# A change to a kernel

A Trainium2 kernel in raw Bass. Each change is traced through the code before it is run; then its result is given, and at the end why.

## The inputs

From the reference program:

~~~python
kernel_name = 'mk_decoder_postln_d2_seqx_r4_4b9cbd'
~~~

The reference program's inputs, by name, type and shape:

~~~text
x: float32 [8, 256, 256]
ctx_768: float32 [8, 77, 192]
L0_attn_Wq: float32 [256, 256]
L0_attn_Wk: float32 [256, 256]
L0_attn_Wv: float32 [256, 512]
L0_attn_Wg: float32 [256, 512]
L0_attn_gk_w1: float32 [256, 16]
L0_attn_gk_w2: float32 [16, 256]
L0_attn_gk_b2: float32 [256]
L0_attn_g_norm_w: float32 [128]
L0_attn_Wo: float32 [512, 256]
L0_xattn_Wq: float32 [256, 256]
L0_xattn_bq: float32 [256]
L0_xattn_Wkv: float32 [512, 192]
L0_xattn_bkv: float32 [512]
L0_xattn_Wo: float32 [256, 256]
L0_xattn_bo: float32 [256]
L0_ffn_Wg: float32 [256, 8]
L0_ffn_W1: float32 [8, 256, 512]
L0_ffn_W2: float32 [8, 256, 512]
L0_ffn_W3: float32 [8, 512, 256]
L1_attn_Wq: float32 [256, 256]
L1_attn_bq: float32 [256]
L1_attn_Wk: float32 [256, 256]
L1_attn_bk: float32 [256]
L1_attn_Wv: float32 [256, 256]
L1_attn_bv: float32 [256]
L1_attn_Wo: float32 [256, 256]
L1_attn_bo: float32 [256]
L1_xattn_Wq: float32 [256, 256]
L1_xattn_bq: float32 [256]
L1_xattn_Wk: float32 [192, 256]
L1_xattn_bk: float32 [256]
L1_xattn_Wv: float32 [192, 256]
L1_xattn_bv: float32 [256]
L1_xattn_Wo: float32 [256, 256]
L1_xattn_bo: float32 [256]
L1_ffn_gate_w: float32 [8, 256]
L1_ffn_w1: float32 [8, 256, 256]
L1_ffn_b1: float32 [8, 256]
L1_ffn_w2: float32 [8, 256, 256]
L1_ffn_b2: float32 [8, 256]
~~~

## The kernel

This version passes the check below. Parts that the changes do not touch are left out, as marked.

~~~python
from contextlib import ExitStack
import numpy as np
import concourse.bass as bass
from concourse import mybir
F32 = mybir.dt.float32
F32R = mybir.dt.float32r
I32 = mybir.dt.int32
BF16 = mybir.dt.bfloat16
ALU = mybir.AluOpType
ACT = mybir.ActivationFunctionType
AX = mybir.AxisListType
P = 128
B, L, D = 8, 256, 256
NT = L // P
KC = D // P
TILES = B * NT
PAIRS = B // 2
# ... lines 18 to 23 left out
H, DH = 16, 16
HC = P // (2 * DH)
QC = H // HC
QSCALE = DH ** -0.5
E, FH = 8, 512
# ... lines 29 to 32 left out
CAP = int(1.25 * B * L / E)
assert CAP <= SLOTS1
TRASH = E * SLOTS1
ROWS = max(TILES0 * P, TRASH + 2 * B * L)
assert TRASH <= TILES0 * P
CLAMP = 10000.0
EPS = 1e-5
BIG = 1e30
class Attn:
    def __init__(self, name, prefix, before, selfattn, clip):
        self.name, self.selfattn, self.clip = name, selfattn, clip
        self.prefix, self.pairs_before = prefix, before
        self.keys = P if selfattn else M
        self.key_tiles = NT if selfattn else 1
        self.nk = self.keys * self.key_tiles
        self.bank_heads = 2 if selfattn else 4
        self.turn_bank = 1 if selfattn else 2
        self.rounds = NT * H // (2 * self.bank_heads)
# ... lines 51 to 54 left out
class Both:
    def __init__(self, steps):
        self.steps = steps
def in_turn(stages):
    for stage in stages:
        if isinstance(stage, Both):
            stage.steps()
        else:
            for p in range(2):
                stage(p)
X0 = Attn("x0", "x", 0, False, False)
S1 = Attn("s1", "s", 0, True, False)
X1 = Attn("x1", "x", PAIRS, False, True)
def build_program(nc, dram, out, rows_in, rows_out):
    with ExitStack() as ctx:
# ... lines 70 to 72 left out
        def S(name):
            if name not in sems:
                sems[name] = ctx.enter_context(nc.semaphore(name))
            return sems[name]
# ... lines 77 to 101 left out
        logits = sb("logits", [P, TILES, E])
# ... lines 103 to 141 left out
        W = w0 | w1
# ... lines 143 to 146 left out
        bufs = []
        for p in range(2):
            o = p * (COMMON + REGION)
            b = place(arena, o, o + COMMON, [
                ("xT", (KC, L)), ("xtok", (NT, D)), ("ctxT", (2, M + 1)), ("xA", (NT, D)), ("xB", (NT, D)),
                ("xinT", (KC, L)), ("xb", (NT, D)), ("res", (NT, D)), ("xo", (NT, D)), ("xoT", (KC, L)),
                ("f", (KC,)), ("fx", (KC,)), ("ms", (8,)), ("rms", (8,)), ("st0", (6,)), ("st1", (6,)),
                ("mv", (NT, 2)), ("var", (NT,)), ("rstd", (NT,)), ("nm", (NT, H)), ("rec", (NT, H)),
                ("nmb", (NT * 3 * H // 2,)), ("nmr", (2 * NT * H,)), ("nmTf", (L // 2,))])
# ... lines 156 to 165 left out
            b |= place(parts, 0, 3 * QC * 2 * L, [("qh", (QC, L)), ("ql", (QC, L)), ("KB", (QC, HC, L))])
            b["KBm"] = view(parts, 2 * QC * L, (QC, HC, M))
            b |= place(arena, o + 3 * QC * 2 * L + 1024, o + REGION, [("qf", (QC, L)), ("kl", (QC, L)), ("kh", (QC, L)), ("kp", (QC, L))])
# ... lines 169 to 171 left out
            b["nmb"] = b["nmb"].bitcast(BF16).rearrange("p (t a h) -> p t a h", t=NT, a=3)
            b["nmr"] = b["nmr"].rearrange("p (a t h) -> p a t h", a=2, t=NT)
# ... lines 174 to 185 left out
        ps = ctx.enter_context(nc.psum_tensor("ps", [P, 8, 512], F32))
        def bank(p, n, k=1):
# ... lines 188 to 193 left out
        def load_weight(eng, n, signal):
            src = dram[n]
            dst = W.get(n, always.get(n))
            if n[-2:] in ("bv", "bo") or n == "a_gn":
                src = src.broadcast_to([P, src.shape[1]])
            if n in ("x0_wk", "x0_wv", "x1_wk", "x1_wv"):
                eng.dma_start(dst[:, 0, :], src[0:P, :]).then_inc(S(signal), 16)
                eng.dma_start(dst[0:DC - P, 1, :], src[P:DC, :]).then_inc(S(signal), 16)
            else:
                eng.dma_start(dst, src).then_inc(S(signal), 16)
# ... lines 204 to 207 left out
        def _(sp):
# ... lines 209 to 223 left out
            with sp.Fori(1, PAIRS) as i:
# ... lines 225 to 227 left out
            sp.wait_ge(S("logits"), 2 + B)
            sp.wait_ge(S("store"), B)
# ... lines 230 to 243 left out
            with sp.Fori(0, TILES0 // 2 - 1) as i:
# ... lines 245 to 254 left out
            with sp.Fori(1, PAIRS) as i:
                for p in range(2):
                    sp.wait_ge(S("x_out"), B + 2 * i + p - 1)
                    loads(bass.ds(2 * i + p, 1), p, False)
            sp.wait_ge(S("logits"), 2 + 2 * B)
            sp.wait_ge(S("store"), 2 * B)
# ... lines 261 to 282 left out
            with sp.Fori(0, E // 2 - 1) as i:
# ... lines 284 to 291 left out
                store_rows(E - 2 + p, p)
            for p in range(2):
                sp.wait_ge(S(f"e_out{p}"), 16 * E // 2)
            with sp.Fori(0, PAIRS) as i:
                for p in range(2):
                    sp.wait_ge(S("a_out"), 2 * B + 2 * i + p + 1)
                    sp.dma_start(out[bass.ds(2 * i + p, 1), :, :, :].rearrange("a t p d -> (a p) t d"),
                                 bufs[p].xo).then_inc(S(f"stored{p}"), 16)
            for p in range(2):
                sp.wait_ge(S(f"stored{p}"), 16 * PAIRS)
        @block.scalar
        def _(act):
            for n in always:
                load_weight(act, n, "a_weights")
            for n in ("a_w2", "a_b2", "a_gn", "a_wo"):
                load_weight(act, n, "a_weights")
            for n in x0_names:
                load_weight(act, n, "a_weights")
            nc.scalar.preload_act_table_set("natural_log_exp_and_others")
            def attn_stages(c, i):
                n, wn, i = c.prefix, c.name, i + c.pairs_before
                def xinT(p):
                    act.wait_ge(S(f"{n}_xT_done"), 2 * i + p + 1)
# ... lines 315 to 325 stand in the diff
                def probs():
                    for u in range(c.units):
                        for p in range(2):
                            act.wait_ge(S(f"{n}_ST"), 2 * c.units * i + 2 * u + p + 1)
                            nc.scalar.activation(bufs[p].PT[0:c.keys, u % c.PT_units, :], bank(p, u % 2)[0:c.keys, :],
                                                 ACT.Exp).then_inc(S(f"{n}_PT"), 1)
                def heads(p):
                    act.wait_ge(S(f"{n}_OT_done"), 2 * i + p + 1)
                    nc.scalar.activation(bufs[p].OT, bank(p, 2, 2), ACT.Copy).then_inc(S(f"{n}_OT"), 1)
                def onT(p):
                    act.wait_ge(S(f"{n}_onT_done"), 2 * i + p + 1)
                    nc.scalar.activation(bufs[p].onT, halves(bank(p, 2)), ACT.Copy).then_inc(S(f"{n}_onT"), 1)
                return [xinT, q, shift, Both(probs), heads, onT]
            def outT(i):
                def stage(p):
                    act.wait_ge(S("xoT_done"), 2 * i + p + 1)
                    nc.scalar.activation(bufs[p].xoT, halves(bank(p, 2)), ACT.Copy).then_inc(S("xoT"), 1)
                return [stage]
            def gla_stages(i):
                def v(p):
                    act.wait_ge(S("a_v"), 2 * i + p + 1)
                    nc.scalar.activation(bufs[p].v, bank(p, 2, 2), ACT.Copy).then_inc(S("a_vs"), 1)
                def gate(p):
# ... lines 349 to 378 left out
            with act.Fori(0, PAIRS) as i:
                in_turn(gla_stages(i) + attn_stages(X0, i) + outT(i))
# ... lines 381 to 391 left out
            with act.Fori(0, TILES0 // 4) as i:
# ... lines 393 to 395 left out
            with act.Fori(0, PAIRS) as i:
                in_turn(attn_stages(S1, i) + attn_stages(X1, i) + outT(i + PAIRS))
            router(2)
            with act.Fori(0, E // 4) as i:
# ... lines 400 to 408 left out
        def _(dve):
# ... lines 410 to 415 left out
            v.memset(cnt[:, 0, 3:4], 0.0).then_inc(S("logits"), 2)
            def scale_bias(names, signal):
                for k, n in enumerate(names):
                    ins = v.tensor_scalar(W[n], W[n], QSCALE, None, ALU.mult)
                ins.then_inc(S(signal), 1)
            dve.wait_ge(S("a_weights"), a_loads)
            scale_bias(["x0_bq"], "rescaled")
            v.tensor_scalar(W["a_gn"], W["a_gn"], 0.5, None, ALU.mult).then_inc(S("rescaled"), 1)
            def layernorm(n, p, i, src, dst):
                b = bufs[p]
                w = 2 * i + p + 1
                dve.wait_ge(S(f"{n}_res"), w)
                v.bn_stats(b.st0, src[:, 0, :])
                v.bn_stats(b.st1, src[:, 1, :]).then_inc(S(f"{n}_stats"), 1)
                dve.wait_ge(S(f"{n}_stats"), w)
                v.memset(tick[:, :], 0.0)
                v.bn_aggr(b.mv[:, 0, :], b.st0)
                v.bn_aggr(b.mv[:, 1, :], b.st1).then_inc(S(f"{n}_mv"), 1)
            def normalise(n, p, i, src, dst):
                b = bufs[p]
                dve.wait_ge(S(f"{n}_rstd"), 2 * i + p + 1)
                for t in range(NT):
# ... lines 438 to 444 stand in the diff
                    dve.wait_ge(S(f"{n}_kv"), 4 * i + p + 1)
                    kp = bank(p, 0, 2).rearrange("p a b -> p (a b)")[:, 0:QC * c.nk].rearrange("p (a b) -> p a b", a=QC)
                    kl, kh, parts = b.kl[:, :, 0:c.nk], b.kh[:, :, 0:c.nk], b.kp[:, :, 0:c.nk]
                    v.tensor_tensor(kh.bitcast(F32R), kp, W[f"{wn}_bk"].unsqueeze(2).broadcast_to([P, QC, c.nk]), ALU.add)
                    for k in range(QC):
                        ins = v.tensor_scalar(kl[:, k, :], kp[:, k, :], W[f"{wn}_bk"][:, k:k + 1], lowrow[:, 0:1], ALU.add, ALU.mult)
                    ins.then_inc(S(f"{n}_kT"), 1)
                    dve.wait_ge(S(f"{n}_kT"), 2 * w - 1)
                    v.scalar_tensor_tensor(out=parts.bitcast(F32R), in0=kh, scalar=lowrow[:, 1:2], in1=kl,
                                           op0=ALU.mult, op1=ALU.add).then_inc(S(f"{n}_kT"), 1)
                def values(p):
                    b, w = bufs[p], 2 * i + p + 1
                    dve.wait_ge(S(f"{n}_kv"), 4 * i + 2 + p + 1)
                    bv = W[f"{wn}_bv"].rearrange("p (h d) -> p h d", h=H)
                    for t in range(c.key_tiles):
                        vp = halves(bank(p, 2))[:, t, :] if c.selfattn else bank(p, 1)[:, 0:D]
                        v.tensor_tensor(b.va[0:c.keys, t, :, 0:DH], vp.rearrange("p (h d) -> p h d", h=H)[0:c.keys],
                                        bv[0:c.keys], ALU.add)
# ... lines 463 to 472 stand in the diff
                    hr = 2 * c.bank_heads
                    for r in range(c.rounds):
                        t, g = r // per, r % per
                        dve.wait_ge(S(f"{n}_S"), c.rounds * (2 * i + p) + r + 1)
# ... lines 477 to 497 stand in the diff
                            dve.wait_ge(S(f"{n}_ST0"), 2 * c.units * loop + 2 * u + p + 1)
                            sc = bank(p, u % 2)[0:c.keys, :]
                            v.tensor_scalar(sc, sc, CLAMP, -CLAMP, ALU.min, ALU.max).then_inc(S(f"{n}_clip"), 1)
                def norm(p):
                    b, w = bufs[p], 2 * i + p + 1
                    dve.wait_ge(S(f"{n}_O"), w)
                    o = bank(p, 0, 2).rearrange("p t (h x) -> p t h x", x=2 * DH)
                    v.reciprocal(b.rec, o[:, :, :, DH]).then_inc(S(f"{n}_rec"), 1)
                    dve.wait_ge(S(f"{n}_rec"), w)
                    v.tensor_tensor(b.on.rearrange("p t (h x) -> p t h x", h=H), o[:, :, :, 0:DH],
                                    b.rec.unsqueeze(3).broadcast_to([P, NT, H, DH]), ALU.mult).then_inc(S(f"{n}_on"), 1)
                def residual(p):
                    b, w = bufs[p], 2 * i + p + 1
                    dve.wait_ge(S(f"{n}_wo"), w)
                    dve.wait_ge(S(f"{n}_xb"), w)
                    v.tensor_tensor(b.res, halves(bank(p, 3)), b.xb, ALU.add).then_inc(S(f"{n}_res"), 1)
# ... lines 514 to 520 stand in the diff
                    v.tensor_copy(logits[:, bass.ds(tile + 2 * p, NT), :],
                                  bank(p, 3)[:, 0:NT * E].rearrange("p (t e) -> p t e", t=NT)).then_inc(S("logits"), 1)
                return [stage]
            def gla_stages(i):
                def gate(p):
                    b, w = bufs[p], 2 * i + p + 1
                    dve.wait_ge(S("a_th"), w)
                    v.scalar_tensor_tensor(out=b.gw, in0=b.th, scalar=1.0, in1=bank(p, 2, 2), op0=ALU.add,
                                           op1=ALU.mult).then_inc(S("a_gate"), 1)
                def zbias(p):
                    b, w = bufs[p], 2 * i + p + 1
                    dve.wait_ge(S("a_z"), w)
                    for k in range(KC):
                        ins = v.tensor_scalar(b.zb[:, k, :], bank(p, 3)[:, k * L:(k + 1) * L], W["a_b2"][:, k:k + 1], None, ALU.add)
                    ins.then_inc(S("a_zb"), 1)
                def sums(p):
                    b, w = bufs[p], 2 * i + p + 1
                    dve.wait_ge(S("a_log"), 3 * w)
                    v.scalar_tensor_tensor(out=b.gl, in0=b.zb, scalar=0.0, in1=b.la, op0=ALU.min,
                                           op1=ALU.subtract).then_inc(S("a_gl"), 1)
                    dve.wait_ge(S("a_gl"), w)
                    for k in range(KC):
                        ins = v.tensor_tensor_scan(b.G[:, k, :], ones[:, :], b.gl[:, k, :], 0.0, ALU.mult, ALU.add)
# ... lines 544 to 547 left out
                    v.tensor_tensor(b.f, b.G[:, :, P + mid], b.G[:, :, mid], ALU.subtract)
                    v.tensor_tensor(b.Dd.rearrange("p k (t s) -> p (k t) s", t=NT), g4,
                                    g4[:, :, mid:mid + 1].broadcast_to([P, KC * NT, P]), ALU.subtract).then_inc(S("a_Dd"), 1)
# ... lines 551 to 573 left out
                def residual(p):
# ... lines 575 to 578 left out
                def final(p):
                    normalise("a", p, i, bufs[p].res, bufs[p].xA)
                return [zbias, sums, scaled, gate, mask, gated, residual, final]
            with dve.Fori(0, PAIRS) as i:
                in_turn(gla_stages(i) + attn_stages(X0, i, lambda b: b.xo) + outlogits(i, 4 * i))
# ... lines 584 to 590 left out
            def router(nth, over_all):
                dve.wait_ge(S("logits"), 2 + B * nth)
                src = logits[:, :, :]
                for k in range(2):
# ... lines 595 to 599 left out
                    if k == 0:
                        link(v.scalar_tensor_tensor(out=masked[:, :, :], in0=hot[:, 0], scalar=-BIG, in1=logits[:, :, :],
                                                    op0=ALU.mult, op1=ALU.add))
                        src = masked[:, :, :]
                v.tensor_tensor(top[:, 4, :], top[:, 2, :], top[:, 0, :], ALU.subtract)
                v.tensor_tensor(rt[:, :, :], logits[:, :, :], wide(0), ALU.subtract).then_inc(S("top2"), 1)
# ... lines 606 to 618 left out
            def choose(dst, values):
                for k in range(2):
                    link(v.tensor_tensor(part[:, :, :], by_expert(hot[:, k]), values, ALU.mult))
                    link(v.tensor_reduce(dst[:, k, :], part[:, :, :].rearrange("p e t -> p t e"), axis=AX.X, op=ALU.add))
            def ranks(nth):
                dve.wait_ge(S("counted"), nth)
                before, total = ps[:, 4, 0:P], ps[:, 4, P:2 * P]
# ... lines 626 to 629 left out
                link(v.tensor_tensor(rank[:, :, :], part[:, :, :], rank[:, :, :], ALU.subtract))
                link(v.tensor_tensor(rank[:, :, :], rank[:, :, :], by_expert(before.rearrange("p (t e) -> p t e", e=E)), ALU.add))
                link(v.tensor_tensor(rank[:, :, :], rank[:, :, :], by_expert(masked[:, :, :]), ALU.subtract))
            def dispatch0():
# ... lines 634 to 637 left out
                link(v.tensor_tensor(cnt[:, 3, :], cnt[:, 2, :], cnt[:, 1, :], ALU.subtract))
# ... lines 639 to 648 left out
            def dispatch1():
# ... lines 650 to 655 left out
                link(v.tensor_tensor(two, slot[:, :, :], trash[:, :, :], ALU.subtract))
# ... lines 657 to 685 left out
            with dve.Fori(1, TILES0 // 2 - 1) as i:
# ... lines 687 to 693 left out
                outputs0(TILES0 - 2 + p, p, TILES0 // 2 - 1)
            dve.wait_ge(S("c_weights"), c_loads)
            scale_bias(["s1_bq", "x1_bq"], "rescaled")
            def mixed(i, ph, xout, first=False):
                def stats(p):
                    b = bufs[p]
                    if ph == 2:
                        dve.wait_ge(S("a_out"), 2 * B + 2 * i + p - 1)
                    dve.wait_ge(S(f"gathered{p}"), 64 * (PAIRS * (ph - 1) + i + 1))
                    for k in range(2):
                        for t in range(NT):
                            tile = 4 * i + 2 * p + t
                            before = xres[:, bass.ds(tile, 1), :].rearrange("p a d -> p (a d)") if k == 0 else b.res[:, t, :]
                            ins = v.scalar_tensor_tensor(out=b.res[:, t, :], in0=bufs[p].yg[:, k, t, :],
                                                         scalar=wts[:, k, bass.ds(tile, 1)], in1=before,
                                                         op0=ALU.mult, op1=ALU.add)
                        ins.then_inc(S("mixed" if k == 0 else "a_res"), 1)
                        if k == 0:
                            dve.wait_ge(S("mixed"), B * (ph - 1) + 2 * i + p + 1)
                    layernorm("a", p, i + ph * PAIRS, b.res, None)
                def final(p):
                    if ph == 2 and not first:
# ... lines 716 to 724 stand in the diff
            def rows1(e, p):
                dve.wait_ge(S("e_X"), e + 1)
                v.tensor_copy(experts1[p].xT, ps[:, 0:2, 0:SLOTS1]).then_inc(S("e_xT"), 1)
            def outputs1(e, p, h, first=False):
                dve.wait_ge(S("e_y"), e + 1)
                if not first:
                    dve.wait_ge(S(f"e_out{p}"), 16 * h)
                b = experts1[p]
                v.tensor_tensor(b.y, ps[:, 4 + 2 * p:6 + 2 * p, :].rearrange("p a (t d) -> p (a t) d", d=D)[:, 0:ST1, :],
                                b.b2.unsqueeze(1).broadcast_to([P, ST1, D]), ALU.add).then_inc(S("e_ys"), 1)
            rows1(0, 0)
            for p in range(2):
                rows1(p + 1, 1 - p)
                outputs1(p, p, 0, True)
            with dve.Fori(1, E // 2 - 1) as i:
                for p in range(2):
                    rows1(2 * i + p + 1, 1 - p)
                    outputs1(2 * i + p, p, i)
            rows1(E - 1, 1)
            for p in range(2):
                outputs1(E - 2 + p, p, E // 2 - 1)
            in_turn(mixed(0, 2, lambda b: b.xo, True))
            with dve.Fori(1, PAIRS) as i:
                in_turn(mixed(i, 2, lambda b: b.xo))
        @block.gpsimd
        def _(pool):
            g = nc.gpsimd
            pool.wait_ge(S("memsets"), 5)
            pool.wait_ge(S("rescaled"), 2)
            pool.wait_ge(S("a_weights"), a_loads)
            def rstd(n, p, i):
                b, w = bufs[p], 2 * i + p + 1
                pool.wait_ge(S(f"{n}_mv"), w)
# ... lines 758 to 764 stand in the diff
                    pool.wait_ge(S(f"{before[0]}_out"), before[1] + 2 * loop + p + 1)
                    g.tensor_tensor(b.xb, xin(b), W[f"{wn}_bo"].unsqueeze(1).broadcast_to([P, NT, D]), ALU.add).then_inc(S(f"{n}_xb"), 1)
                def headkeys(p):
                    b, w = bufs[p], 2 * i + p + 1
                    pool.wait_ge(S(f"{n}_kT"), 2 * w)
                    kb = b.KB if c.selfattn else b.KBm
                    for k in range(QC):
# ... lines 772 to 778 stand in the diff
                    g.tensor_copy(xres[:, bass.ds(4 * i + 2 * p, NT), :], bufs[p].xo).then_inc(S("store"), 1)
                return [stage]
            def scatter(nth):
                pool.wait_ge(S("dispatched"), 2 * nth - 1)
                pool.wait_ge(S("cleared"), 16)
                pool.wait_ge(S("store"), B * nth)
                for t in range(TILES):
                    for k in range(2):
                        g.indirect_dma_start(rows_in[:, :], bass.IndirectOffsetOnAxis(ap=scat[:, k, t:t + 1], axis=0),
                                             xres[:, t, :], None).then_inc(S("scattered"), 16)
            def gather(i, ph):
                def stage(p):
                    w = B * (ph - 1) + 2 * i + p + 1
                    if not (ph == 1 and type(i) is int and i == 0):
                        pool.wait_ge(S("a_res"), B * ph + 2 * i + p - 1)
                    g.tensor_copy(gidx[:, p, :, :], gath[:, :, bass.ds(4 * i + 2 * p, NT)]).then_inc(S("gidx"), 1)
                    pool.wait_ge(S("gidx"), w)
                    g.tensor_tensor(ptick[:, :], eps[:, 0:1], eps[:, 0:1], ALU.add)
                    for k in range(2):
                        for t in range(NT):
                            g.indirect_dma_start(bufs[p].yg[:, k, t, :], None, rows_out[0:TILES0 * P if ph == 1 else TRASH, :],
                                                 bass.IndirectOffsetOnAxis(ap=gidx[:, p, k, t:t + 1], axis=0)
                                                 ).then_inc(S(f"gathered{p}"), 16)
                return [stage]
            def gla_stages(i):
                def gate(p):
                    b, w = bufs[p], 2 * i + p + 1
                    pool.wait_ge(S("a_gate"), w)
                    gw = b.gw.rearrange("p t (h d) -> p (t h) d", h=GH)
                    g.tensor_tensor(gw, gw, W["a_gn"].unsqueeze(1).broadcast_to([P, NT * GH, GDV]), ALU.mult).then_inc(S("a_gatew"), 1)
                def rms(p):
                    b, w = bufs[p], 2 * i + p + 1
                    pool.wait_ge(S("a_ms"), w)
                    g.tensor_tensor(b.ms, b.ms, eps[:, :], ALU.add).then_inc(S("a_msv"), 1)
                    pool.wait_ge(S("a_msv"), w)
                    g.tensor_tensor(b.rms, b.ms, neghalf[:, :], ALU.pow).then_inc(S("a_rms"), 1)
                    pool.wait_ge(S("a_rms"), w)
                    pool.wait_ge(S("a_y"), w)
                    y = b.y.rearrange("p t (h d) -> p (t h) d", h=GH)
                    g.tensor_tensor(y, y, b.rms.unsqueeze(2).broadcast_to([P, NT * GH, GDV]), ALU.mult).then_inc(S("a_yn"), 1)
                return [gate, rms, lambda p: rstd("a", p, i)]
            with pool.Fori(0, PAIRS) as i:
                in_turn(gla_stages(i) + attn_stages(X0, i, ("a", 0), lambda b: b.xA) + store(0, i))
            scatter(1)
            pool.wait_ge(S("c_weights"), c_loads)
            for p in range(2):
                pool.wait_ge(S(f"t_out{p}"), 16 * TILES0 // 2)
# ... lines 826 to 836 stand in the diff
            scatter(2)
            for p in range(2):
                pool.wait_ge(S(f"e_out{p}"), 16 * E // 2)
            pool.wait_ge(S("dispatched"), 4)
            for p in range(2):
                gather(0, 2)[0](p)
            with pool.Fori(0, PAIRS - 1) as i:
                in_turn(gather(i + 1, 2) + [lambda p: rstd("a", p, i + 2 * PAIRS)])
            for p in range(2):
                rstd("a", p, 3 * PAIRS - 1)
        @block.tensor
        def _(pe):
            mm, tr = nc.tensor.matmul, nc.tensor.transpose
            def attn_stages(c, loop, before, xin, inputs):
                n, wn, i = c.prefix, c.name, loop + c.pairs_before
                def turn(p):
                    b = bufs[p]
                    pe.wait_ge(S(f"{before[0]}_out"), before[1] + 2 * loop + p + 1)
                    for k in range(KC):
                        for t in range(NT):
                            ins = tr(bank(p, c.turn_bank)[:, k * L + t * P:k * L + (t + 1) * P], xin(b)[:, t, k * P:(k + 1) * P], ident[:, :])
                    ins.then_inc(S(f"{n}_xT_done"), 1)
                def feat(p, first, wt, src, rows, cols):
                    dst = bank(p, first, 2).rearrange("p a b -> p (a b)")
                    for m in range(QC):
                        for k in range(KC):
                            ins = mm(dst[:, m * cols:(m + 1) * cols], wt[0:rows[k], k, m * P:(m + 1) * P],
                                     src[0:rows[k], k, 0:cols], start=(k == 0), stop=(k == KC - 1))
                    return ins
                def project_k(p):
                    b = bufs[p]
                    if c.selfattn:
                        pe.wait_ge(S(f"{n}_xinT"), 2 * i + p + 1)
                        ins = feat(p, 0, W[f"{wn}_wk"], b.xinT, (P, P), L)
                    else:
                        pe.wait_ge(S(f"{inputs}{p}"), (64 if inputs == "a_in" else 32) * (loop + 1))
                        ins = feat(p, 0, W[f"{wn}_wk"], b.ctxT, (P, DC - P), M)
                    ins.then_inc(S(f"{n}_kv"), 1)
                def project_q(p):
                    pe.wait_ge(S(f"{n}_xinT"), 2 * i + p + 1)
                    feat(p, 2, W[f"{wn}_wq"], bufs[p].xinT, (P, P), L).then_inc(S(f"{n}_q"), 1)
# ... lines 878 to 884 stand in the diff
                                ins = mm(bank(p, 2)[:, t * D:(t + 1) * D], b.xinT[:, k, t * P:(t + 1) * P], W[f"{wn}_wv"][:, k, :],
                                         start=(k == 0), stop=(k == KC - 1))
                            else:
                                rows = (P, DC - P)[k]
                                ins = mm(bank(p, 1)[0:M, 0:D], b.ctxT[0:rows, k, 0:M], W[f"{wn}_wv"][0:rows, k, :],
                                         start=(k == 0), stop=(k == KC - 1))
                    ins.then_inc(S(f"{n}_kv"), 1)
# ... lines 892 to 898 stand in the diff
                        t, g = r // per, r % per
                        if t == 0:
                            last = ((2 * g + 2) * c.bank_heads - 1) // HC
                            pe.wait_ge(S(f"{n}_KB"), QC * (w - 1) + last + 1)
                        if r >= 2:
                            pe.wait_ge(S(f"{n}_Smax"), c.rounds * (2 * i + p) + r - 1)
                        for j in range(2):
                            h = (2 * g + j) * c.bank_heads
                            k, hh = h // HC, h % HC
                            dst = bank(p, 2 * (r % 2) + j)
                            ins = mm(dst[:, 0:c.bank_heads * c.nk], b.qh[:, k, t * P:(t + 1) * P],
                                     kb[:, k, hh:hh + c.bank_heads, :].rearrange("p h k -> p (h k)"),
                                     start=True, stop=not c.selfattn)
                            if c.selfattn:
                                for a in range(c.bank_heads):
                                    ins = mm(dst[:, a * L + (1 - t) * P:a * L + (2 - t) * P], identb[:, :], winmask[:, t, :],
                                             start=False, stop=(a == c.bank_heads - 1))
                        ins.then_inc(S(f"{n}_S"), 1)
                def shift(p):
                    b = bufs[p]
                    pe.wait_ge(S(f"{n}_nmb"), 2 * i + p + 1)
                    for t in range(NT):
                        ins = mm(bank(p, 3)[0:3 * H, t * P:(t + 1) * P], b.nmb[:, t].rearrange("p a h -> p (a h)"), identb[:, :],
                                 start=True, stop=True)
                    ins.then_inc(S(f"{n}_nmT_done"), 1)
                def attend():
                    def products(p, u):
                        b = bufs[p]
# ... lines 927 to 932 stand in the diff
                            h = u if c.selfattn else 2 * u + a
                            kt = a if c.selfattn else 0
                            k, hh = h // HC, h % HC
                            cols = bank(p, u % 2)[0:c.keys, a * L:(a + 1) * L]
                            key = kb[:, k, hh, kt * P:kt * P + c.keys]
                            mm(cols, key, b.qh[:, k, :], start=(a == 0), stop=False, skip_group_check=True)
                            ins = mm(cols, key, b.ql[:, k, :], start=False, stop=c.clip, skip_group_check=True)
                            if c.selfattn:
                                ins = mm(cols[:, (1 - kt) * P:(2 - kt) * P], identb[:, :], winmask[:, kt, :], start=False, stop=False,
                                         skip_group_check=True)
                        if c.clip:
                            ins.then_inc(S(f"{n}_ST0"), 1)
                    def shifted(p, u):
                        if c.clip:
                            pe.wait_ge(S(f"{n}_clip"), 2 * c.units * loop + 2 * u + p + 1)
                        for a in range(2):
                            h = u if c.selfattn else 2 * u + a
                            ins = mm(bank(p, u % 2)[0:c.keys, a * L:(a + 1) * L], headrow[:, h, 0:c.keys], bufs[p].nmT,
                                     start=False, stop=True, skip_group_check=True)
                        ins.then_inc(S(f"{n}_ST"), 1)
                    def values(p, u0):
                        b = bufs[p]
                        pe.wait_ge(S(f"{n}_PT"), 2 * c.units * i + 2 * (u0 + c.units_at_once - 1) + p + 1)
                        for kt in range(c.key_tiles):
                            for j in range(4):
# ... lines 958 to 960 left out
                                ins = mm(bank(p, 2 + gg // 2)[32 * j:32 * j + 32, (gg % 2) * L:(gg % 2 + 1) * L],
                                         b.va[0:c.keys, kt, h, :], b.PT[0:c.keys, u % c.PT_units, half * L:(half + 1) * L],
                                         start=(kt == 0), stop=(kt == c.key_tiles - 1))
                        return ins
                    for p, u in ((0, 0), (1, 0), (0, 1), (1, 1)) if c.clip else ((0, 0), (0, 1), (1, 0), (1, 1)):
# ... lines 966 to 971 left out
                    for u in range(c.units):
# ... lines 973 to 978 left out
                        if (u + 1) % c.units_at_once == 0:
                            for p in range(2):
                                ins = values(p, u + 1 - c.units_at_once)
# ... lines 982 to 1009 left out
                return first + [scores, Both(attend), untranspose, turn_out, project_out]
            def out_stages(first, r, i):
                def turn(p):
                    b, w = bufs[p], 2 * i + p + 1
                    pe.wait_ge(S("x_out"), first + w)
                    for k in range(KC):
                        for t in range(NT):
                            ins = tr(bank(p, 2)[:, k * L + t * P:k * L + (t + 1) * P], b.xo[:, t, k * P:(k + 1) * P], ident[:, :])
# ... lines 1018 to 1027 left out
            def gla_stages(i):
                def keys(p):
                    b, w = bufs[p], 2 * i + p + 1
                    pe.wait_ge(S(f"a_in{p}"), 64 * (i + 1))
                    pe.wait_ge(S("logits"), w)
# ... lines 1033 to 1091 left out
                return [keys, decay, tokens("a_wv", "a_v"), tokens("a_wg", "a_g"), scores, mix, turn, project_out]
            pe.wait_ge(S("a_weights"), a_loads)
            with pe.Fori(0, PAIRS) as i:
                in_turn(gla_stages(i) + attn_stages(X0, i, ("a", 0), lambda b: b.xA, "a_in") + out_stages(0, r0, i))
# ... lines 1096 to 1125 left out
            def tile0(j, p, h, before=None, first=False, last=False):
                e = expert_of(j)
                before = expert_of(j - 1) if before is None else before
# ... lines 1129 to 1132 left out
                if not last:
                    pe.wait_ge(S("t_hT"), j)
                    turn0(1 - p, h)
                outputs0(j - 1, 1 - p, before, first)
# ... lines 1137 to 1148 left out
            with pe.Fori(1, TILES0 // 2 - 1) as i:
                e = tile0(2 * i + 1, 1, i + 1)
                tile0(2 * i + 2, 0, i + 1, e)
            e = tile0(TILES0 - 1, 1, 0, last=True)
# ... lines 1153 to 1155 left out
            with pe.Fori(0, PAIRS) as i:
                in_turn(attn_stages(S1, i, ("a", B), lambda b: b.xA, "") + attn_stages(X1, i, ("s", 0), lambda b: b.xB, "c_in") \
                        + out_stages(B, r1, i))
# ... lines 1159 to 1164 left out
            def expert1(e, p, h, first=False, last=False):
# ... lines 1166 to 1172 left out
                if not last:
# ... lines 1174 to 1186 left out
            with pe.Fori(1, E // 2 - 1) as i:
# ... lines 1188 to 1190 left out
            expert1(E - 1, 1, E // 2 - 1, last=True)
def kernel(**inputs):
# ... lines 1193 to 1201 left out
    d = {"x": a["x"].reshape(B, NT, P, D), "xT": a["x"].transpose(0, 2, 1).reshape(B, KC, P, L),
# ... lines 1203 to 1241 left out
    low = (r // DH % 2).astype(np.float32)
    d["lowrow"] = np.stack([low, 1 - 2 * low], 1)
# ... lines 1244 to 1258 left out
    out = nc.dram_tensor("out_x", (B, NT, P, D), F32, kind="ExternalOutput").ap()
# ... lines 1260 to 1263 left out
    return r.results[0]["out_x"].reshape(B, L, D)
~~~

## The check

Each version is built for the chip and then run in the instruction-level simulator with its race detector on. The run must end, and the outputs must be finite and agree with the reference within bounds. A version can fail by a data race, a semaphore race, a deadlock, NaN or inf, wrong values, a read of memory that it has not written, or a refusal by the build. The simulator fills memory that was never written with NaN and refuses most reads of bytes that still belong to an earlier tile. The race detector takes semaphore waits and drains, with what follows from them, as order. Queue order serves between TensorE's matmuls and transposes, except in the row-tile case below; on another engine it does not order a compute instruction's write after an earlier compute instruction's read, whatever the distance. It also counts as data races, when nothing orders them, two engines on one PSUM bank and 32-partition quadrant, reads included; two matmuls from different row tiles of one tiling mode into one bank and quadrant; and two Pool instructions in which different Q7 cores both read or both write the same 16 partitions, the cores being counted from each operand's start partition. A wait on an engine's compute instruction covers its earlier compute instructions. Most reads of SBUF or PSUM bytes last written under another tensor's name are refused, padding included.

## Change 1, to the kernel above

~~~diff
--- before.py
+++ after.py
@@ -315,11 +315,11 @@
                     nc.scalar.activation(bufs[p].xinT, halves(bank(p, c.turn_bank)), ACT.Copy).then_inc(S(f"{n}_xinT"), 1)
                 def q(p):
                     act.wait_ge(S(f"{n}_q"), 2 * i + p + 1)
-                    for dst in (bufs[p].qf, bufs[p].qh):
+                    for dst in (bufs[p].qh, bufs[p].qf):
                         for k in range(QC):
                             ins = nc.scalar.activation(dst[:, k, :], bank(p, 2 + k // 2)[:, k % 2 * L:(k % 2 + 1) * L], ACT.Identity,
                                                        bias=W[f"{wn}_bq"][:, k:k + 1], scale=QSCALE)
-                    ins.then_inc(S(f"{n}_qh"), 1)
+                        ins.then_inc(S(f"{n}_qh"), 1)
                 def shift(p):
                     act.wait_ge(S(f"{n}_nmT_done"), 2 * i + p + 1)
                     nc.scalar.activation(bufs[p].nmT, bank(p, 3)[0:3 * H, 0:L], ACT.Copy).then_inc(S(f"{n}_nmT"), 1)
@@ -438,7 +438,7 @@
                     ins = v.tensor_scalar(dst[:, t, :], src[:, t, :], b.mv[:, t, 0:1], b.rstd[:, t:t + 1],
                                           ALU.subtract, ALU.mult)
                 ins.then_inc(S(f"{n}_out"), 1)
-            def attn_stages(c, loop, xout):
+            def attn_stages(c, loop, xout, between=()):
                 n, wn, i = c.prefix, c.name, loop + c.pairs_before
                 def keys(p):
                     b, w = bufs[p], 2 * i + p + 1
@@ -463,10 +463,6 @@
                         v.memset(b.va[0:c.keys, t, :, DH:DH + 1], 1.0)
                         ins = v.memset(b.va[0:c.keys, t, :, DH + 1:2 * DH], 0.0)
                     ins.then_inc(S(f"{n}_va"), 1)
-                def low(p):
-                    b = bufs[p]
-                    dve.wait_ge(S(f"{n}_qh"), 2 * i + p + 1)
-                    v.tensor_tensor(b.ql, b.qf, b.qh, ALU.subtract).then_inc(S(f"{n}_qs"), 1)
                 def maxima(p):
                     b, w = bufs[p], 2 * i + p + 1
                     per = c.rounds // NT
@@ -477,21 +473,33 @@
                         src = bank(p, 2 * (r % 2), 2)[:, :, 0:c.bank_heads * c.nk].rearrange("p a (h k) -> p a h k", k=c.nk)
                         v.tensor_reduce(b.nm[:, t, g * hr:(g + 1) * hr].rearrange("p (a h) -> p a h", a=2), src,
                                         axis=AX.X, op=ALU.max, negate=True).then_inc(S(f"{n}_Smax"), 1)
-                    dve.wait_ge(S(f"{n}_Smax"), c.rounds * w)
-                    steps = 4 * (2 * i + p)
-                    if c.clip:
-                        ins = v.tensor_scalar(b.nmr[:, 0], b.nm, CLAMP, -CLAMP, ALU.min, ALU.max)
-                    else:
-                        ins = v.tensor_copy(b.nmr[:, 0], b.nm)
-                    ins.then_inc(S(f"{n}_nm"), 1)
-                    dve.wait_ge(S(f"{n}_nm"), steps + 1)
-                    v.tensor_copy(b.nmb[:, :, 0, :], b.nmr[:, 0]).then_inc(S(f"{n}_nm"), 1)
-                    dve.wait_ge(S(f"{n}_nm"), steps + 2)
-                    v.tensor_tensor(b.nmr[:, 1], b.nmr[:, 0], b.nmb[:, :, 0, :], ALU.subtract).then_inc(S(f"{n}_nm"), 1)
-                    dve.wait_ge(S(f"{n}_nm"), steps + 3)
-                    v.tensor_copy(b.nmb[:, :, 1, :], b.nmr[:, 1]).then_inc(S(f"{n}_nm"), 1)
-                    dve.wait_ge(S(f"{n}_nm"), steps + 4)
-                    v.tensor_tensor(b.nmb[:, :, 2, :], b.nmr[:, 1], b.nmb[:, :, 1, :], ALU.subtract).then_inc(S(f"{n}_nmb"), 1)
+                def split():
+                    def step(k, p):
+                        return S(f"{n}_nm"), 8 * i + 2 * k + p + 1
+                    for p in range(2):
+                        b = bufs[p]
+                        dve.wait_ge(S(f"{n}_Smax"), c.rounds * (2 * i + p + 1))
+                        if c.clip:
+                            ins = v.tensor_scalar(b.nmr[:, 0], b.nm, CLAMP, -CLAMP, ALU.min, ALU.max)
+                        else:
+                            ins = v.tensor_copy(b.nmr[:, 0], b.nm)
+                        ins.then_inc(S(f"{n}_nm"), 1)
+                    for p in range(2):
+                        b = bufs[p]
+                        dve.wait_ge(*step(0, p))
+                        v.tensor_copy(b.nmb[:, :, 0, :], b.nmr[:, 0]).then_inc(S(f"{n}_nm"), 1)
+                    for p in range(2):
+                        b = bufs[p]
+                        dve.wait_ge(*step(1, p))
+                        v.tensor_tensor(b.nmr[:, 1], b.nmr[:, 0], b.nmb[:, :, 0, :], ALU.subtract).then_inc(S(f"{n}_nm"), 1)
+                    for p in range(2):
+                        b = bufs[p]
+                        dve.wait_ge(*step(2, p))
+                        v.tensor_copy(b.nmb[:, :, 1, :], b.nmr[:, 1]).then_inc(S(f"{n}_nm"), 1)
+                    for p in range(2):
+                        b = bufs[p]
+                        dve.wait_ge(*step(3, p))
+                        v.tensor_tensor(b.nmb[:, :, 2, :], b.nmr[:, 1], b.nmb[:, :, 1, :], ALU.subtract).then_inc(S(f"{n}_nmb"), 1)
                 def clip():
                     for u in range(c.units):
                         for p in range(2):
@@ -514,7 +522,7 @@
                     layernorm(n, p, i, b.res, None)
                 def final(p):
                     normalise(n, p, i, bufs[p].res, xout(bufs[p]))
-                return [keys, values, low, maxima] + [Both(clip)] * c.clip + [norm, residual, final]
+                return [keys, values, maxima, Both(split), *between] + [Both(clip)] * c.clip + [norm, residual, final]
             def outlogits(i, tile):
                 def stage(p):
                     dve.wait_ge(S("logits_done"), 2 * i + p + 1)
@@ -716,9 +724,14 @@
                         dve.wait_ge(S(f"stored{p}"), 16 * i)
                     normalise("a", p, i + ph * PAIRS, bufs[p].res, xout(bufs[p]))
                 return [stats, final]
-            with dve.Fori(0, PAIRS) as i:
-                in_turn(mixed(i, 1, lambda b: b.xA) + attn_stages(S1, i, lambda b: b.xB) + attn_stages(X1, i, lambda b: b.xo) \
+            def second(i, last=False):
+                ahead = [] if last else mixed(i + 1, 1, lambda b: b.xA)
+                in_turn(attn_stages(S1, i, lambda b: b.xB, ahead) + attn_stages(X1, i, lambda b: b.xo)
                         + outlogits(i + PAIRS, 4 * i))
+            in_turn(mixed(0, 1, lambda b: b.xA))
+            with dve.Fori(0, PAIRS - 1) as i:
+                second(i)
+            second(PAIRS - 1, True)
             router(2, True)
             ranks(2)
             dispatch1()
@@ -758,7 +771,7 @@
                 g.tensor_tensor(b.var, b.mv[:, :, 1], eps[:, 0:NT], ALU.add).then_inc(S(f"{n}_var"), 1)
                 pool.wait_ge(S(f"{n}_var"), w)
                 g.tensor_tensor(b.rstd, b.var, neghalf[:, 0:NT], ALU.pow).then_inc(S(f"{n}_rstd"), 1)
-            def attn_stages(c, loop, before, xin):
+            def attn_stages(c, loop, before, xin, between=()):
                 n, wn, i = c.prefix, c.name, loop + c.pairs_before
                 def xb(p):
                     b = bufs[p]
@@ -772,7 +785,11 @@
                         ins = g.tensor_tensor(kb[:, k], b.kp[:, k, 0:c.nk].unsqueeze(1).broadcast_to([P, HC, c.nk]),
                                               rowmask[:, :].unsqueeze(2).broadcast_to([P, HC, c.nk]), ALU.mult)
                         ins.then_inc(S(f"{n}_KB"), 1)
-                return [xb, headkeys, lambda p: rstd(n, p, i)]
+                def low(p):
+                    b = bufs[p]
+                    pool.wait_ge(S(f"{n}_qh"), 2 * (2 * i + p + 1))
+                    g.tensor_tensor(b.ql, b.qf, b.qh, ALU.subtract).then_inc(S(f"{n}_qs"), 1)
+                return [xb, headkeys, low, *between, lambda p: rstd(n, p, i)]
             def store(first, i):
                 def stage(p):
                     pool.wait_ge(S("x_out"), first + 2 * i + p + 1)
@@ -826,11 +843,11 @@
             for p in range(2):
                 gather(0, 1)[0](p)
             def second(i, last=False):
-                stages = [lambda p: rstd("a", p, i + PAIRS)]
-                if not last:
-                    stages += gather(i + 1, 1)
-                in_turn(stages + attn_stages(S1, i, ("a", B), lambda b: b.xA) \
+                ahead = [] if last else gather(i + 1, 1) + [lambda p: rstd("a", p, i + 1 + PAIRS)]
+                in_turn(attn_stages(S1, i, ("a", B), lambda b: b.xA, ahead)
                         + attn_stages(X1, i, ("s", 0), lambda b: b.xB) + store(B, i))
+            for p in range(2):
+                rstd("a", p, PAIRS)
             with pool.Fori(0, PAIRS - 1) as i:
                 second(i)
             second(PAIRS - 1, True)
@@ -878,7 +895,7 @@
                 def project_v(p):
                     b, w = bufs[p], 2 * i + p + 1
                     if c.selfattn:
-                        pe.wait_ge(S(f"{n}_qh"), w)
+                        pe.wait_ge(S(f"{n}_qh"), 2 * w)
                     for t in range(c.key_tiles):
                         for k in range(KC):
                             if c.selfattn:
@@ -892,7 +909,7 @@
                 def scores(p):
                     b, w = bufs[p], 2 * i + p + 1
                     kb = b.KB if c.selfattn else b.KBm
-                    pe.wait_ge(S(f"{n}_qs"), w)
+                    pe.wait_ge(S(f"{n}_qh"), 2 * w)
                     pe.wait_ge(S(f"{n}_va"), w)
                     per = c.rounds // NT
                     for r in range(c.rounds):
@@ -927,6 +944,7 @@
                         kb = b.KB if c.selfattn else b.KBm
                         if u < 2:
                             pe.wait_ge(S(f"{n}_Smax"), c.rounds * (2 * i + p + 1))
+                            pe.wait_ge(S(f"{n}_qs"), 2 * i + p + 1)
                         else:
                             pe.wait_ge(S(f"{n}_PT"), 2 * c.units * i + 2 * (u - 2) + p + 1)
                         for a in range(2):
~~~

### Trace

1. Hunks in order.
 - ACT `q`: writes `qh` then `qf`, with one `{n}_qh` increment per buffer (2 per stage).
 - DVE `attn_stages` gains `between`, and `low` is removed.
 - The tail of `maxima` becomes `split`, run for both p and stepped by `{n}_nm`; it touches `nm`, `nmr`, `nmb`.
 - The stage list gains `Both(split), *between`.
 - DVE phase 1: `mixed(0)` comes first; `second(i)` runs `mixed(i+1)` inside S1. This touches `res`, `yg`, `xres`, `mv`, `xA`.
 - Pool: `low` is added (`qf`, `qh` to `ql`, increments `{n}_qs`), with `between` after it; `second` moves gather and `rstd("a")`.
 - PE: `project_v` and `scores` wait `{n}_qh` at 2w; `products` waits `{n}_qs`.

2. `{n}_qh` counts. `ins.then_inc(S(f"{n}_qh"), 1)` is now inside the `dst` loop. Stage (i=0,p=0) gives 1, 2; (0,1) gives 3, 4; (3,1) gives 15, 16. For prefix x, X1 begins at i=4 with 17, 18. The waits are 2w = 2(2i+p+1): 2, 4, ..., 16, then 18. Each is reached only by the second buffer's last activation, and all increments come from ACT. The counts agree.

3. Does `scores` still have its banks? It lost `qs`, whose DVE writer followed `keys` and `values`. `pe.wait_ge(S(f"{n}_va"), w)` still covers the DVE reads of bank 0/1 (keys) and of bank 2 or 1 (values). `{n}_qh` at 2w covers both ACT passes over banks 2 and 3. `project_v` on S1 overwrites bank 2 only after the same 2w. `KB` has its own wait. Only `qh`, not `ql`, is read in the scores matmuls. Closed.

4. `ql` on its new engine. `g.tensor_tensor(b.ql, b.qf, b.qh, ALU.subtract)` has SBUF operands only, so the Trainium skill's rule that GpSimd cannot touch PSUM is kept. All start on the same full partition range, so each Q7 core meets its own partitions. RAW: Pool waits 2(2i+p+1), so `qf` and `qh` are complete. The reader is `products`, which for u<2 now waits `{n}_qs` at 2i+p+1; u=0 is issued first for each p, so every later `ql` read follows. Closed for read after write.

5. Can ACT overwrite `qf` while Pool still reads it? The next `q` stage waits `{n}_q`, from PE `project_q`. PE has by then issued the previous attend, where it waited `qs` for both p. From S1 to X1 the names differ, but PE program order carries the chain: s_qs, then x_q. Likewise Pool's next write of `ql` waits qh, after ACT waited q, after PE's reads of `ql`. If `PT` shares the `qf` area, its first write waits `ST`, after `products` waited `qs`. The overlay lines are left out; the order holds for anything behind the attend.

6. `split` values. There are eight `{n}_nm` increments per pair: p0, p1 for the copy, nmb0, nmr1 and nmb1. Waits are `8 * i + 2 * k + p + 1`. At i=0: k=0 gives 1, 2; k=1 gives 3, 4; k=2 gives 5, 6; k=3 gives 7, 8. At i=3, k=3, p=1 it is 32 = 8·4. X1 starts at 33 for i=4. Each dependent instruction waits for its producer of the same p, and the increments come in DVE order. The last subtraction increments `nmb` once per p. Matches.

7. Does delaying p=0's split block PE? PE's list is `first + [scores, Both(attend), ...]`, so both scores stages end without needing `nmb`; inside scores only `Smax` is awaited. DVE finishes both maxima, then splits. `shift` needs `nmb` afterwards. No cycle. The old reader of `nmb` on PE is its earlier shift, behind the `{n}_S` that DVE waits for in maxima; old DVE reads of `nmb`, `nmr` and `nm` lie behind self-waits on `{n}_Smax`.

8. `mixed(i+1)` overwrites `xA` during S1(i). PE `turn` read `xA` before the `s_S` that DVE waited for. Pool `xb` also reads `xA`: DVE `final` waits `a_rstd`, and Pool issues xb, headkeys, low, gather, rstd in that order, so the increment covers `xb`. X1 reads `xB`, not `xA`. Closed.

9. Shared `res`, `mv`, `rstd`, `var`. Then S1 `residual(i)` writes `res` on DVE after `final(i+1)` read it; DVE queue order alone would not serve. `norm` does `dve.wait_ge(S(f"{n}_rec"), w)`, a self-wait on a reciprocal issued after both finals, which covers those reads. Pool's read of `mv` is closed by `a_rstd`. Pool's S1 rewrite of `var` and `rstd` waits `s_mv`, issued by DVE after `final`. In the other direction, mixed's write of `res` follows X1(i-1)'s reads through the self-waits on kT and Smax.

10. Gather and deadlock. Pre-loop gather(0) and `rstd("a", p, PAIRS)` serve `mixed(0)`: gathered 64, a_mv 9 and 10. In trip i, gather(i+1) waits `a_res` at B+2i+p+1: for i=0, 9 and 10, both already given by mixed(0); for i=2, 13 and 14, given by mixed(2) in trip 1. DVE waits `gathered` at 64(i+2): 128, 192, 256. Pool's gather sits after `low`, which needs only ACT; ACT needs only PE. `rstd("a", i+1+PAIRS)` waits a_mv 2(i+5)+p+1, to 16 for i=2, p=1. Then `rstd("s")` follows residual. The final trip has `ahead = []` on both engines. No cycle.

11. Reuse of `yg` and `gidx`: `a_res` for the same p follows DVE's reads of `yg` in k=0 and k=1, the latter being the incrementing group, and DVE's wait on gathered. The old placement also kept `yg` alive through S1, so its space does not meet attention's. `xres` tiles of i+1 are read while `store(B, i)` writes tiles of i only; store of i+1 waits its own x_out.

12. Weighing: no step left a fault. The riskiest new access is S1's DVE write of `res` after the interposed normalise, closed by `dve.wait_ge(S(f"{n}_rec"), w)`; next is early `xA`, closed by `a_rstd`. What remains is the unseen placement of buffers. The forecast is that the version passes.

Verdict before the run: it passes the check (chance of passing: 85 in 100).

### Result

The version failed with a data race.

~~~text
PsumBankConflict: PSUM bank conflict (core 0): PE WRITE(ps) and the earlier DVE READ(ps) both use PSUM bank 3, partitions 0-31, and nothing orders them: the earlier instruction is DVE instruction #773 and engine PE is only synchronized with DVE instructions through #772.
Prior Instruction I-1980 : DVE TensorCopy out=[dt.float32@sb_logits_set:R[DVE_tmp_1985][[128, 128], [1, 16]]] in=[dt.float32@ps_set+1536:[[4096, 128], [1, 16]]]  update:S[logits]++1
Current Instruction I-4309 :  PE Matmult out=[dt.float32@ps_set+1536:[[4096, 128], [1, 256]]] in=[dt.float32@sb_arena_set+2204:[[35072, 128], [1, 256]], dt.float32@sb_wreg_set+256:[[8192, 128], [1, 128]]] start_tensor_calc=True stop_tensor_calc=False tile_size=(128, 128) tile_position=(0, 0) 
~~~

## Trying a fix

DVE instruction #773 is the `outlogits` copy of `bank(p, 3)` at p=0 (I-1980), which increments `logits`. The PE matmul I-4309 writes offset 1536, bank 3, with weights at +256: S1 `project_q`, m=2, k=0, of the next pair. PE is ordered only through DVE #772. Before the change, `mixed(i+1)` stood after `outlogits(i)`, so the `a_out` wait in `turn` covered the copy. With `ahead` passed into S1, `a_out` for pair i+1 precedes X1(i) and its logits copy. `x_out`, awaited for the output stage, precedes that copy too. PE needs its own `logits` wait, as `keys` has in the first loop. Count: 2 from the memset, B from the first phase, 2(i-1)+p+1 copies, hence B+2i+p+1. Placing it in S1 `project_q` keeps `mixed` early and covers bank 7 at p=1.

~~~diff
--- before.py
+++ after.py
@@ -891,4 +891,6 @@
                     ins.then_inc(S(f"{n}_kv"), 1)
                 def project_q(p):
+                    if c.selfattn:
+                        pe.wait_ge(S("logits"), B + 2 * loop + p + 1)
                     pe.wait_ge(S(f"{n}_xinT"), 2 * i + p + 1)
                     feat(p, 2, W[f"{wn}_wq"], bufs[p].xinT, (P, P), L).then_inc(S(f"{n}_q"), 1)
~~~

The wait reaches B+2i+p+1 only with the same-p copy of the previous pair, so bank 3 or 7 is free. Trip 0 asks for 9 and 10, both already given before the router. The copy waits only for PE's earlier `logits_done`, so no cycle arises, and all `logits` increments come from DVE. Other orders that `a_out` once carried appear held by `x_out` and `x_mv`; left-out placements and stages remain the main risk of a hidden second fault. Chance of passing: 86 in 100.

The patched version passed the check.

The pass confirms the cause: one `logits` wait before S1 `project_q` orders the copy ahead of the bank 3 write and, at p=1, of the bank 7 write. It cures the fault and keeps `mixed(i + 1)` early. It holds all of S1 `project_q` behind the previous pair's logits copy of the same p. The shared bank forbids that overlap only for m=2 and m=3; the matmuls of m=0 and m=1 write bank 2 or 6 and could have run beside the copy. The run shows no second fault in the simulator; the patched version was not run on a chip.

## Why change 1 failed

The deciding rule, from the check and the Trainium skill's PSUM page, is that two engines may not touch one bank and quadrant unordered, reads included. Before the change, a wait meant for `xA` gave that order by queue position alone. On a chip an overlap raises `PSUM_COLLISION` with wrong reads, and an early matmul overwrites the logits; how often was not measured.

The trace in hindsight. No step visited the edge that broke. Step 8 treated moving `mixed(i + 1)` as a question about `xA`, and step 10 as one about counts and deadlock. Neither asked what else PE's wait on `a_out` had been covering. Step 3 checked `scores` against the readers of its banks within one pair, but no step checked `project_q`, which writes bank 3 earlier, against the previous trip's last DVE reader of that bank. Step 12's weighing therefore lacked the fault.

The printed code showed it. In the passing loop `mixed` opens the trip, after the previous trip's `outlogits`, while in `second` `ahead` stands before `outlogits`. `turn` waits `S(f"{before[0]}_out")` with `("a", B)`, and `project_q` waits only `xinT`, which is ACT's. Following these waits into trip 1 finds no DVE increment made at or after `outlogits(0)`. Part of PE's output stages and its list of first stages are left out; that they hold no such wait either is shown by the message, which has PE ordered only through DVE #772.

The counts in steps 2, 6 and 10 hold. Step 7 says that inside `scores` "only `Smax` is awaited"; the printed code also waits `qh`, `va` and `KB` there. None of the three needs `nmb`, so the step's conclusion stands. Step 7 also puts the old reads of `nm` behind self-waits on `{n}_Smax`. The next reduces overwrite `nm` before that wait; the order comes from `dve.wait_ge(*step(0, p))`, which follows the read of `nm` in `split`.

To carry over. When a stage that signals another engine is moved earlier in its queue, list the instructions its wait used to cover and now leaves behind it. Check what each of them touches, in SBUF and by PSUM bank and quadrant, against the waiting engine's next accesses, across the loop's back edge. In PSUM a read against a read counts too.
